# A change to a kernel

A Trainium2 kernel in raw Bass. Each change is traced through the code before it is run; then its result is given, and at the end why.

## The inputs

The reference program's inputs, by name, type and shape:

~~~text
x: float32 [32, 128, 128]
itok_B_0_8: int32 [32]
fside_Bx8_0: float32 [32, 8]
condB_sharedgateprob: float32 [32]
L0_cond_W1: float32 [10, 128, 32]
L0_cond_b1: float32 [10, 32]
L0_cond_W2: float32 [10, 32, 128]
L0_cond_b2: float32 [10, 128]
L0_cond_gamma: float32 [10, 128]
L0_cond_beta: float32 [10, 128]
L0_attn_W_in: float32 [4, 512, 128]
L0_attn_conv_w: float32 [4, 256, 4]
L0_attn_conv_b: float32 [4, 256]
L0_attn_W_x: float32 [4, 40, 256]
L0_attn_W_dt: float32 [4, 256, 8]
L0_attn_b_dt: float32 [4, 256]
L0_attn_A_log: float32 [4, 256, 16]
L0_attn_Dp: float32 [4, 256]
L0_attn_W_out: float32 [4, 128, 256]
L0_attn_ln_w: float32 [4, 128]
L0_attn_ln_b: float32 [4, 128]
L0_cond2_Wg: float32 [8, 128, 512]
L0_cond2_Wu: float32 [8, 128, 512]
L0_cond2_Wd: float32 [8, 512, 128]
L0_cond2_Sg: float32 [128, 512]
L0_cond2_Su: float32 [128, 512]
L0_cond2_Sd: float32 [512, 128]
L0_ffn_wg: float32 [128, 8]
L0_ffn_w_gate: float32 [8, 128, 512]
L0_ffn_w_down: float32 [8, 512, 128]
~~~

## The kernel

This version passes the check below. Parts that the changes do not touch are left out, as marked.

~~~python
import concourse.bass as bass
from concourse import mybir
from contextlib import ExitStack
NSEQ, T, D = 32, 128, 128
NL, DI, NS, NTAP = 4, 256, 16, 4
DTR = 8
NX = 2 * NS + DTR
G = 4
NG = NSEQ // G
TOK = G * T
NH = DI // 128
NIT = NL * NG
# ... lines 13 to 15 left out
NE, F, NF = 8, 512, 4
NE1 = NE + 1
CAP = 2 * NSEQ * T // NE
NSLOT = NE * CAP
NCH = CAP // 128
EPS = 1e-5
CR = 8
NDA, NHB, NGB, NDB = 4, 4, 4, 2
NK = NS // 2
NSTEP = NH * NK
ROUND = NG // 2
NPR = NS // 4
NST = NE1 * NF
NB = NE1
NDF = NG // 2
NDT = NG - NDF
NSTR = NDF * NST + NB
FIRST = NL * ROUND - 1
RING0 = FIRST - 2
# ... lines 35 to 47 stand in the diff
V_AT = [7, 9, 11, 13, 15, 17, 19, 20, 21]
D_AT = [9, 10, 12, 14, 16, 18, 20, 21, 22]
T_AT, X_AT = 2, 7
P_SUM = 11
PAIRED = [0, 2, 3, 5, 7, 8, 9, 13, 14, 15]
LNEXP = "natural_log_exp_and_others"
FAR = 65536.0
RW = D + 4
f32, bf16, i32, u32 = mybir.dt.float32, mybir.dt.bfloat16, mybir.dt.int32, mybir.dt.uint32
ALU, ACT, AX = mybir.AluOpType, mybir.ActivationFunctionType, mybir.AxisListType
ds = bass.ds
def layer(t):
# ... lines 60 to 72 stand in the diff
def stream(at, i, k):
    return [NB * v + m for v in range(NDF * NF + 1) for m in range(NB) if NSTEP * (FIRST + v) + at[m] == NSTEP * i + k]
def openings(at, i, k, lead):
    return [n // NF for n in range(NSTR) if n % NF == 0 and NSTEP * (FIRST + n // NB) + at[n % NB] - lead == NSTEP * i + k]
def pair(i, k):
    return k if k < NK else (k - NK if i < RING0 else NSTEP - 1 - k)
def slot(i, s):
    return s if i < RING0 else (s % NPR if (i - RING0) % 2 == 0 else NPR - 1 - s % NPR)
def spreads():
    held, last, count, plan = {}, {}, {}, []
    for i in range(NIT):
        for k in range(NSTEP):
            s = pair(i, k)
            j = slot(i, s)
            if held.get(j) != (i, s):
                free = last.get(j, -1) + 1
# ... lines 89 to 91 left out
            last[j] = NSTEP * i + k
    return plan
def wave_phase(nc, A, K, M, out):
    ctx = ExitStack()
    with ctx:
# ... lines 97 to 103 left out
        h_res, ident, wbc = K["h_res"], K["ident"], K["wbc"]
# ... lines 105 to 112 left out
        vare, rstd, negm, nmr = (sb(n, [128, G]) for n in ("vare", "rstd", "negm", "nmr"))
# ... lines 114 to 117 left out
        dt = [sb(f"dt{p}", [128, NH, G, T]) for p in range(2)]
        soft = sb("soft", [128, NH, TOK])
        dtu = sb("dtu", [128, NH, TOK])
# ... lines 121 to 133 left out
        xin = soft[:, 0, :].rearrange("p (q d) -> p q d", q=G)
# ... lines 135 to 144 left out
        cw = [dtu[:, :, :].rearrange("p c t -> p (c t)")] + [b[:, :, :].rearrange("p c t -> p (c t)") for b in (u[1], sz[1])] + [dt[1][:, :, :, :].rearrange("p c q t -> p (c q t)")]
# ... lines 146 to 154 left out
        psW = ps("psW", [128, TOK])
        first_use = {"x0": dB[0][:, 0, :], "x1": dB[0][:, 1, :], "bcdt": dB[0][:, 0, :], "dt0": dB[0][:, 1, :]}
        names = ("wcur_ld wready wfree dbu da scan prod half red stat moments rs rstd_ok centred skipped par_ok kept_ok soft_ok dt_ok dtu_ok placed silu_ok "
                 "ycopied ygated gave moved cleared zero zeroed x_ld x1_ok x_st gated gfree sg_ok scaled upped acted downed sum_ok").split()
        (wcur_ld, wready, wfree, dbu, da, scan, prod, half, red, stat, moments, rs, rstd_ok, centred, skipped, par_ok, kept_ok, soft_ok, dt_ok, dtu_ok, placed, silu_ok,
         ycopied, ygated, gave, moved, cleared, zero, zeroed, x_ld, x1_ok, x_st, gated, gfree, sg_ok, scaled, upped, acted, downed, sum_ok) = (sem(n) for n in names)
        ids_ld, raw_ld, cw_ld, wo_ld, par_ld, moe_ld, cst, tapped, saved = (sem(n) for n in "ids_ld raw_ld cw_ld wo_ld par_ld moe_ld cst tapped saved".split())
        xT_up, xT_ok, hid_up, hid_ok, cond_up, cond_ok, stats_ok, var_ok, a_rs, h_ok, a_ok = (
            sem("a_" + n) for n in "xT_up xT_ok hid_up hid_ok cond_up cond_ok stats_ok var_ok rs h_ok neg".split())
        a_st, pch, half_ln, half_dt, half_dtu = (sem(n) for n in "a_st pch half_ln half_dt half_dtu".split())
        ad_ld = [sem(f"ad_ld{p}") for p in range(NAB)]
        b_ld, c_ld = ([sem(f"{n}_ld{j}") for j in range(NS // 2)] for n in "bc")
        g_ld, ud_ld = ([sem(f"{n}_ld{j}") for j in range(NXW)] for n in ("fg", "fud"))
        W = psw_uses()
        plan = spreads()
        loads = {}
        for i, k, s, j, free in plan:
            loads[i, k] = 16 * sum(1 for a, b, _, l, _ in plan if l == j and (a, b) <= (i, k))
        def tile(lo, hi, j):
            return lo[:, j, :, :] if j < NPR else hi[:, j - NPR, :, :]
        def arrived(eng, ld, i, k):
# ... lines 176 to 186 stand in the diff
        def residents(d):
            return h_res[:, G * d:G * (d + 1), :]
        def flat(d):
            return residents(d).rearrange("p q d -> p (q d)")
        def use_g(n):
            return (NST + 1) * (n // NST) + 1 + n % NST
        def use_t(d):
            return (NST + 1) * d
        def expert(n):
            return n % NST // NF, n % NF
        def bank_of(t, what):
            return first_use[what] if t == 0 and what in first_use else psW[:, :]
        with nc.Block() as block:
            @block.sync
            def _(sp):
                def load_adapter(g):
# ... lines 203 to 227 left out
                def weights(t):
                    lay, p = layer(t), t % 2
                    sp.wait_ge(wready, W["dt1", t - 1] + 1)
# ... lines 231 to 234 left out
                    sp.dma_start(wxcur[:, :, :], A["W_xT"][lay].rearrange("(c p) r -> p c r", p=128)).then_inc(wcur_ld, 16)
                    sp.dma_start(wdcur[32:32 + DTR, :], A["W_dtT"][lay]).then_inc(wcur_ld, 16)
                    sp.dma_start(diag[p][:, :, :], A["diags"][lay].rearrange("p (c d) -> p c d", c=NH)).then_inc(wcur_ld, 16)
                def keep_rows(t):
                    sp.wait_ge(wfree, W["bcdt", t] + 1)
                    sp.dma_start(A["rows"][t % 2], xd[0:2 * NS, :]).then_inc(kept_ok, 16)
                    sp.wait_ge(kept_ok, 16 * (t + 1))
                def spread(i, s, j, free):
                    for lo, hi, row, ld, freed in ((Blo, Bhi, 0, b_ld[j], scan), (Clo, Chi, NS, c_ld[j], prod)):
                        at_least(sp, freed, free)
                        sp.dma_start(tile(lo, hi, j).rearrange("p s t -> p (s t)"),
                                     A["rows"][i % 2, row + 2 * s:row + 2 * s + 2, :].rearrange("s t -> (s t)").unsqueeze(0).broadcast_to([128, 2 * TOK])).then_inc(ld, 16)
                def due(i, k):
                    now = NSTEP * i + k
                    return [(a, s, j, free) for a, b, s, j, free in plan if max(free, NSTEP * (a - 1) + 10) == now and a > 0 or a == 0 and free == now and now > 0]
                def clear(n):
# ... lines 251 to 257 stand in the diff
                    sp.dma_start(out[G * d:G * (d + 1)].rearrange("b t d -> t b d"), residents(d)).then_inc(x_st, 16)
                def load_gate(a):
                    e = a % NE1
                    if a < NXW:
                        sp.wait_ge(moved, helped(NSTEP * NIT))
                        sp.wait_ge(zeroed, 16 * 2 * NE)
                    else:
                        sp.wait_ge(gated, use_g(NF * (a - NXW) + NF - 1) + 1)
                    sp.dma_start(fwg[:, a % NXW, :], A["Wg"][e] if e < NE else A["Sg"]).then_inc(g_ld[a % NXW], 16)
                def load_updown(a):
                    e = a % NE1
                    at_least(sp, downed, NF * (a - NXW + 1))
                    sp.dma_start(fwu[:, a % NXW, :], A["Wu"][e] if e < NE else A["Su"]).then_inc(ud_ld[a % NXW], 16)
                    sp.dma_start(fwd[:, a % NXW, :, :], (A["Wd"][e] if e < NE else A["Sd"]).rearrange("(t p) d -> p t d", p=128)).then_inc(ud_ld[a % NXW], 16)
                sp.dma_start(ids[:, :], A["ids"]).then_inc(ids_ld, 16)
                sp.wait_ge(ids_ld, 16)
# ... lines 274 to 290 left out
                for i in range(NIT):
                    for k in range(NSTEP):
                        if i + 1 < NIT and k == 9:
# ... lines 294 to 296 left out
                        if k == 10 and i + 2 < NIT:
# ... lines 298 to 300 left out
                        d = (i - (FIRST - 1)) // NF
                        if i % NF == (FIRST - 2) % NF and 0 <= d + 1 <= NDF and k == 13:
                            load_x(d + 1)
                        if i % NF == (FIRST - 1) % NF and 0 <= d <= NDF and k == 2:
# ... lines 305 to 316 left out
            def _(pe):
                def turn_x(g):
# ... lines 319 to 321 left out
                    for q in range(G):
                        ins = pe.transpose(psT[g % 2][:, q * T:(q + 1) * T], xg[p][:, q, :], ident[:, :])
                    ins.then_inc(xT_up, 1)
                def hidden(g):
# ... lines 326 to 328 left out
                    for q in range(G):
                        ins = pe.matmul(psY[0:ADP, q * T:(q + 1) * T], lhsT=w12[p][:, q, 0:ADP], rhs=xT[g % 2][:, q * T:(q + 1) * T], start=True, stop=True)
                    ins.then_inc(hid_up, 1)
                def condition(g):
# ... lines 333 to 335 left out
                    for q in range(G):
                        ins = pe.matmul(dB[1][:, g % 2, q * T:(q + 1) * T], lhsT=hT[g % 2][0:ADP + 1, q * T:(q + 1) * T], rhs=w12[p][0:ADP + 1, q, ADP:ADP + D], start=True, stop=True)
                    ins.then_inc(cond_up, 1)
                def transposes(t):
                    pe.wait_ge(centred, t + 1)
                    at_least(pe, wfree, W["T", t])
                    for q in range(G):
                        ins = pe.transpose(psW[:, q * T:(q + 1) * T], xc[:, q, :], ident[:, :])
                    ins.then_inc(wready, 1)
                def pre(t, what):
                    c = int(what[-1] == "1")
                    if what == "x0":
                        pe.wait_ge(wcur_ld, 80 * t + 48)
                        if t == 0:
                            pe.wait_ge(tapped, 1)
                    if what == "bcdt":
                        pe.wait_ge(silu_ok, t + 1)
                    if t > 0 or what == "x0" or what not in first_use:
                        pe.wait_ge(wfree, W[what, t])
                    at = bank_of(t, what)
                    if what in ("x0", "x1"):
                        for k in range(NTAP):
                            ins = pe.matmul(at[:, :], lhsT=wcur[:, k, c * 128:(c + 1) * 128], rhs=xnT[:, :, k:k + T], start=(k == 0), stop=(k == NTAP - 1))
                    if what in ("z0", "z1"):
                        ins = pe.matmul(at[:, :], lhsT=wcur[:, NTAP, c * 128:(c + 1) * 128], rhs=xnT[:, :, NTAP - 1:NTAP - 1 + T], start=True, stop=True)
                    if what == "bcdt":
                        for c in range(NH):
                            ins = pe.matmul(at[0:NX, :], lhsT=wxcur[:, c, :], rhs=u[t % 2][:, c, :], start=(c == 0), stop=(c == NH - 1))
                    if what in ("dt0", "dt1"):
# ... lines 365 to 370 stand in the diff
                def sum_states(i, k):
                    n = NSTEP * i + k
                    pe.wait_ge(prod, n + 1)
                    last = 1 if i >= FIRST and k in PAIRED else 2
                    for j in range(last):
                        ins = pe.matmul(psY[:, :], lhsT=ident[:, :], rhs=gg[k % NGB][:, j, :], start=False, stop=(k % NK == NK - 1 and j == last - 1))
                    ins.then_inc(red, 1)
                def project(t):
                    pe.wait_ge(ygated, NH * (t + 1))
                    pe.wait_ge(wfree, W["outT", t])
                    if t == 0:
                        pe.wait_ge(wo_ld, 16)
                    for c in range(NH):
                        ins = pe.matmul(psW[:, :], lhsT=wo[:, layer(t) * NH + c, :], rhs=yg[t % 2][:, c, :], start=(c == 0), stop=(c == NH - 1))
                    ins.then_inc(wready, 1)
                def turn_back(t):
                    pe.wait_ge(wfree, W["out", t])
                    pe.matmul(psW[:, :], lhsT=ident[:, :], rhs=flat(group(t)), start=True, stop=False)
                    for q in range(G):
                        ins = pe.matmul(psW[:, q * T:(q + 1) * T], lhsT=yg[t % 2][:, 0, q * T:(q + 1) * T], rhs=ident[:, :], start=False, stop=(q == G - 1))
                    ins.then_inc(wready, 1)
                def transpose_x(d):
                    pe.wait_ge(x1_ok, d + 1)
                    if d == 0:
                        pe.wait_ge(scan, NSTEP * (FIRST - 1))
                    at_least(pe, gfree, use_t(d))
                    for q in range(G):
                        ins = pe.transpose(psG[:, q * T:(q + 1) * T], h_res[:, G * d + q, :], ident[:, :])
# ... lines 399 to 402 left out
                        pe.wait_ge(g_ld[e % NXW], 16 * (n // (NF * NXW) + 1))
                    pe.wait_ge(gfree, use_g(n))
                    pe.matmul(psG, lhsT=fwg[:, e % NXW, f * 128:(f + 1) * 128], rhs=flat(n // NST), start=True, stop=True).then_inc(gated, 1)
                def up(n):
                    e, f = expert(n)
                    if f == 0:
                        pe.wait_ge(ud_ld[e % NXW], 32 * (n // (NF * NXW) + 1))
                        pe.wait_ge(scaled, n // NF + 1)
                    at_least(pe, acted, n)
                    pe.matmul(psU, lhsT=fwu[:, e % NXW, f * 128:(f + 1) * 128], rhs=xw[:, e % NXW, :], start=True, stop=True).then_inc(upped, 1)
                def down(n):
                    e, f = expert(n)
                    pe.wait_ge(acted, n + 1)
                    if n % NST == 0:
                        at_least(pe, sum_ok, n // NST)
                    pe.matmul(psD[:, :], lhsT=fwd[:, e % NXW, f, :], rhs=sg[:, n % NSLG, :], start=(n % NST == 0), stop=(n % NST == NST - 1 or n == NSTR - 1)).then_inc(downed, 1)
# ... lines 419 to 426 stand in the diff
                            project(t)
                        if what == "out":
                            turn_back(t)
                        if what == "T":
                            transposes(t)
                pe.wait_ge(cst, 1)
                turn_x(0)
                hidden(0)
                condition(0)
                turn_x(1)
                hidden(1)
                turn_x(2)
                condition(1)
                hidden(2)
                transposes(0)
                condition(2)
                turn_x(3)
                pre(0, "x0")
                pre(0, "x1")
# ... lines 446 to 449 left out
                pre(0, "z0")
                pre(0, "z1")
                condition(4)
                turn_x(5)
                pre(0, "bcdt")
# ... lines 455 to 458 left out
                pre(0, "dt0")
                turn_x(7)
                condition(6)
                pre(0, "dt1")
# ... lines 463 to 465 left out
                pre(1, "x0")
                for i in range(NIT):
                    for k in range(NSTEP):
# ... lines 469 to 472 left out
                        if k == T_AT and i >= FIRST - 1 and (i - FIRST + 1) % NF == 0:
                            transpose_x((i - FIRST + 1) // NF)
# ... lines 475 to 483 left out
                for k in range(NSTEP):
                    for n in stream(U_AT, NIT, k):
                        up(n)
                    for n in stream(D_AT, NIT, k):
                        down(n)
                    if k == 2:
                        project(NIT - 1)
                    if k == 4:
                        turn_back(NIT - 1)
            @block.scalar
            def _(act):
                def copy_xT(g):
                    act.wait_ge(xT_up, g + 1)
                    at_least(act, hid_up, g - 1)
                    act.activation(xT[g % 2], psT[g % 2][:, :], ACT.Copy).then_inc(xT_ok, 1)
                def relu(g):
                    act.wait_ge(hid_up, g + 1)
                    at_least(act, cond_up, g - 1)
                    for q in range(G):
                        ins = act.activation(hT[g % 2][0:ADP, q * T:(q + 1) * T], psY[0:ADP, q * T:(q + 1) * T], ACT.Relu, bias=w12[g % NAB][0:ADP, q, ADP + D:ADP + D + 1])
                    ins.then_inc(hid_ok, 1)
                def first_u(c):
                    act.wait_ge(wready, W[f"x{c}", 0] + 1)
                    act.activation(u[0][:, c, :], bank_of(0, f"x{c}"), ACT.Silu, bias=parc[:, 2 + c:3 + c]).then_inc(wfree, 1)
                def first_z(c):
                    act.wait_ge(wready, W[f"z{c}", 0] + 1)
                    act.activation(sz[0][:, c, :], psW[:, :], ACT.Silu).then_inc(wfree, 1)
                def first_rows():
                    act.wait_ge(wready, W["bcdt", 0] + 1)
                    act.activation(xd[0:NX, :], bank_of(0, "bcdt")[0:NX, :], ACT.Copy).then_inc(wfree, 1)
                def first_step(c):
                    act.wait_ge(wready, W[f"dt{c}", 0] + 1)
                    act.activation(dt[0][:, c, :, :].rearrange("p q t -> p (q t)"), bank_of(0, f"dt{c}"), ACT.Relu, bias=parc[:, 4 + c:5 + c])
                    act.activation(soft[:, c, :], bank_of(0, f"dt{c}"), ACT.Abs, bias=parc[:, 4 + c:5 + c]).then_inc(wfree, 1)
                def first_softplus(c):
                    act.wait_ge(wfree, W[f"dt{c}", 0] + 1)
                    act.activation(soft[:, c, :], soft[:, c, :], ACT.Exp, scale=-1.0).then_inc(half_ln, 1)
                    act.wait_ge(half_ln, 2 * c + 1)
                    act.activation(soft[:, c, :], soft[:, c, :], ACT.Ln, bias=1.0).then_inc(half_ln, 1)
                def centre(t):
                    act.wait_ge(rstd_ok, t + 1)
                    if t > 0:
                        act.wait_ge(wready, W["T", t - 1] + 1)
                    for q in range(G):
                        ins = act.activation(xc[:, q, :], h_res[:, group(t) * G + q, :], ACT.Identity, scale=rstd[:, q:q + 1], bias=nmr[:, q:q + 1])
                    ins.then_inc(centred, 1)
                def pre(t, what):
                    c, p, lay = int(what[-1] == "1"), t % 2, layer(t)
                    if what == "params":
                        if t > 0:
                            act.wait_ge(wfree, W["dt1", t - 1] + 1)
                        at_least(act, da, NSTEP * (t - 1))
                        act.activation(parc[:, :], par[:, lay, :], ACT.Copy)
                        act.activation(Acur[p][:, :], negA[:, lay, :], ACT.Copy).then_inc(par_ok, 1)
                        act.wait_ge(par_ok, t + 1)
                    if what == "norm":
                        act.wait_ge(wready, W["T", t] + 1)
                        act.activation(xnT[:, :, NTAP - 1:NTAP - 1 + T], psW[:, :].rearrange("p (q t) -> p q t", q=G), ACT.Identity,
                                       scale=parc[:, 0:1], bias=parc[:, 1:2]).then_inc(wfree, 1)
                    if what in ("x0", "x1"):
                        act.wait_ge(wready, W[what, t] + 1)
# ... lines 545 to 548 left out
                                act.wait_ge(saved, 16 * 2 * NL)
                        act.activation(u[p][:, c, :], psW[:, :], ACT.Identity, bias=parc[:, 2 + c:3 + c]).then_inc(wfree, 1)
                    if what in ("z0", "z1"):
                        act.wait_ge(wready, W[what, t] + 1)
                        at_least(act, ygated, NH * (t - 1))
                        act.activation(sz[p][:, c, :], psW[:, :], ACT.Copy).then_inc(wfree, 1)
                    if what == "silu":
                        act.wait_ge(wfree, W["z1", t] + 1)
                        act.activation(u[p][:, :, :], u[p][:, :, :], ACT.Silu).then_inc(silu_ok, 1)
                        act.activation(sz[p][:, :, :], sz[p][:, :, :], ACT.Silu)
                        if FIRST <= t - 1:
                            silu_gates(t - 1 - FIRST)
                        act.preload_act_table_set(LNEXP)
                    if what == "bcdt":
                        act.wait_ge(wready, W["bcdt", t] + 1)
                        at_least(act, kept_ok, 16 * t)
# ... lines 565 to 571 stand in the diff
                        act.activation(soft[:, c, :], psW[:, :], ACT.Abs, bias=parc[:, 4 + c:5 + c]).then_inc(wfree, 1)
                    if what == "softplus":
                        whole = soft[:, :, :].rearrange("p c t -> p (c t)")
                        act.wait_ge(wfree, W["dt1", t] + 1)
# ... lines 576 to 581 stand in the diff
                    else:
                        act.wait_ge(dtu_ok, t + 1)
                    if t < RING0:
                        at_least(act, scan, NSTEP * (t - 1) + NK * (c + 1))
                    else:
                        act.wait_ge(dbu, made(NSTEP * t + NK * c))
                    act.activation((psT[c] if t < RING0 else psT[0])[:, :], dtu[:, c, :], ACT.Copy).then_inc(placed, 1)
                def copy_sums(i, c):
                    act.wait_ge(red, NSTEP * i + NK * (c + 1))
                    if i > 1:
                        act.wait_ge(wready, W["out", i - 2] + 1)
                    act.activation(yg[i % 2][:, c, :], psY[:, :], ACT.Copy).then_inc(ycopied, 1)
                def place_delta(t):
                    act.wait_ge(wready, W["outT", t] + 1)
                    act.activation(yg[t % 2][:, 0, :], psW[:, :], ACT.Copy).then_inc(wfree, 1)
                def added(t):
                    act.wait_ge(wready, W["out", t] + 1)
                    act.activation(flat(group(t)), psW[:, :], ACT.Copy).then_inc(wfree, 1)
                def move_given(i, k):
                    n = NSTEP * i + k
                    act.wait_ge(gave, helped(n) + 1)
                    at_least(act, scan, n + 1 - NDB)
                    act.activation(dB[k % NDB][:, :, :], given[helped(n) % 2], ACT.Copy).then_inc(moved, 1)
                def decay(i, k):
                    n, c = NSTEP * i + k, k // NK
                    if k == 0 and i == 0:
# ... lines 608 to 614 stand in the diff
                        ins = act.activation(dA[k % NDA][:, j, :, 1:T], dt[i % 2][:, c, :, 1:T], ACT.Exp, scale=Acur[i % 2][:, s:s + 1])
                    ins.then_inc(da, 1)
                def place_x(d):
                    act.wait_ge(gated, use_t(d) + 1)
                    act.wait_ge(x_st, 16 * (d + 1))
                    act.activation(flat(d), psG, ACT.Copy).then_inc(gfree, 1)
                def place_gate(n):
                    act.wait_ge(gated, use_g(n) + 1)
                    if n == 0:
                        act.wait_ge(prod, NSTEP * RING0)
                    at_least(act, downed, n + 1 - NSLG)
                    act.activation(sg[:, n % NSLG, :], psG, ACT.Copy).then_inc(gfree, 1)
                def silu_gates(v):
                    act.wait_ge(gfree, use_g(NB * v + NB - 1) + 1)
                    lo = NB * v % NSLG
                    for a, b in ((lo, min(lo + NB, NSLG)), (0, lo + NB - NSLG)):
# ... lines 631 to 633 left out
                def place_sum(d):
                    act.wait_ge(downed, NST * (d + 1))
                    act.activation(flat(d), psD[:, :], ACT.Copy).then_inc(sum_ok, 1)
# ... lines 637 to 649 left out
                centre(0)
# ... lines 651 to 655 left out
                centre(1)
                first_u(1)
                act.wait_ge(wfree, W["x1", 0] + 1)
# ... lines 659 to 669 left out
                first_step(0)
                copy_xT(7)
                first_step(1)
                relu(7)
                act.preload_act_table_set(LNEXP)
                first_softplus(0)
                first_softplus(1)
                place_dtu(0, 0)
                for i in range(NIT):
                    for k in range(NSTEP):
                        if k > 0 and assisted(i, k - 1):
                            move_given(i, k - 1)
                        for n in stream(C_AT, i, k):
                            place_gate(n)
                        if k == X_AT and i >= FIRST - 1 and (i - FIRST + 1) % NF == 0:
                            place_x((i - FIRST + 1) // NF)
# ... lines 686 to 691 stand in the diff
                                silu_gates(i - FIRST)
                                act.preload_act_table_set(LNEXP)
                            if what == "centre" and i + 2 < NIT:
                                centre(i + 2)
                            if what == "outT" and i > 0:
                                place_delta(i - 1)
                            if what == "added" and i > 0:
                                added(i - 1)
                            if what == "sums1" and i > 0:
                                copy_sums(i - 1, 1)
                            if what == "sums0":
                                copy_sums(i, 0)
                            if what == "dtu1" and i < RING0:
                                place_dtu(i, 1)
                            if what == "dtu0" and 0 < i < RING0:
                                place_dtu(i, 0)
                            if what == "turn0" and i >= RING0:
                                place_dtu(i, 0)
                            if what == "turn1" and i >= RING0:
                                place_dtu(i, 1)
                        decay(i, k)
                copy_sums(NIT - 1, 1)
                place_delta(NIT - 1)
                added(NIT - 1)
                act.wait_ge(downed, NSTR)
                act.activation(K["part"][:, :], psD[:, :], ACT.Copy).then_inc(sum_ok, 1)
            @block.vector
            def _(dve):
# ... lines 720 to 753 left out
                def first_dt(c):
                    step = dt[0][:, c, :, :].rearrange("p q t -> p (q t)")
                    dve.wait_ge(half_ln, 2 * c + 2)
                    dve.tensor_tensor(step, step, soft[:, c, :], ALU.add).then_inc(half_dt if c == 0 else dt_ok, 1)
                    dve.wait_ge(half_dt if c == 0 else dt_ok, 1)
# ... lines 759 to 761 left out
                    dve.tensor_tensor(dtu[:, c, :], step, u[0][:, c, :], ALU.mult).then_inc(half_dtu if c == 0 else dtu_ok, 1)
                def input_term(i, k):
                    n, c, s = NSTEP * i + k, k // NK, pair(i, k)
# ... lines 765 to 769 left out
                    b, free = (k % NDB, n + 1 - NDB) if i < RING0 else (0, n)
                    at_least(dve, scan, free)
                    dve.tensor_tensor(dB[b][:, :, :], (psT[c] if i < RING0 else psT[0])[:, :].unsqueeze(1).broadcast_to([128, 2, TOK]), tile(Blo, Bhi, slot(i, s)), ALU.mult).then_inc(dbu, 1)
                def scan_step(i, k):
                    n = NSTEP * i + k
                    dve.wait_ge(da, n + 1)
                    if assisted(i, k):
                        dve.wait_ge(moved, helped(n) + 1)
# ... lines 778 to 780 left out
                    b = k % NDB if i < RING0 else 0
                    dve.tensor_tensor_scan(out=hh[k % NHB][:, :, :].rearrange("p c t -> p (c t)"), data0=dA[k % NDA][:, :, :, :].rearrange("p c q t -> p (c q t)"),
                                           data1=dB[b][:, :, :].rearrange("p c t -> p (c t)"), initial=0.0, op0=ALU.mult, op1=ALU.add).then_inc(scan, 1)
                def statistics(t):
                    if t >= ROUND and layer(t) > 0:
                        dve.wait_ge(wfree, W["out", t - ROUND] + 1)
# ... lines 787 to 822 left out
                for i in range(NIT):
                    for k in range(NSTEP):
                        if k == 6 and i + 2 < NIT:
                            statistics(i + 2)
                        input_term(i, k)
                        for n in stream(V_AT, i, k - 1) if k else stream(V_AT, i - 1, NSTEP - 1):
                            act_product(n)
                        scan_step(i, k)
                for n in stream(V_AT, NIT - 1, NSTEP - 1):
                    act_product(n)
                for k in range(NSTEP):
                    for n in stream(V_AT, NIT, k):
                        act_product(n)
            @block.gpsimd
            def _(pool):
# ... lines 838 to 843 left out
                link(pool.memset(ident[:, :], 0.0))
                link(pool.affine_select(out=ident[:, :], in_=ident[:, :], compare_op=ALU.not_equal, fill=1.0,
# ... lines 846 to 861 left out
                def taps(l):
# ... lines 863 to 867 left out
                    for c in range(NH):
                        pool.tensor_scalar(diag[0][:, c, :] if l == 0 else dg[:, l, c, :], ident[:, :], par[:, l, 6 + c:7 + c], None, ALU.mult)
                    for k in range(NTAP):
                        at = cw[l][:, k * DI:(k + 1) * DI]
                        ins = pool.tensor_tensor(wcur[:, k, :] if l == 0 else at, wraw[:, l, :], at, ALU.mult)
                    ins.then_inc(tapped, 1)
                def deviation(t):
                    pool.wait_ge(moments, t + 1)
                    at_least(pool, centred, t)
                    pool.tensor_tensor(vare[:, :], mv[:, :, 1], K["eps"][:, :], ALU.add)
                    pool.tensor_scalar(negm[:, :], mv[:, :, 0], -1.0, None, ALU.mult).then_inc(rs, 1)
                    pool.wait_ge(rs, 2 * t + 1)
                    pool.tensor_tensor(rstd[:, :], vare[:, :], K["nhalf"][:, :], ALU.pow).then_inc(rs, 1)
                    pool.wait_ge(rs, 2 * t + 2)
                    pool.tensor_tensor(nmr[:, :], negm[:, :], rstd[:, :], ALU.mult).then_inc(rstd_ok, 1)
                def time_step(t):
                    pool.wait_ge(soft_ok, 2 * t)
# ... lines 885 to 891 stand in the diff
                def gate(i, c):
                    pool.wait_ge(ycopied, NH * i + c + 1)
                    pool.tensor_tensor(yg[i % 2][:, c, :], yg[i % 2][:, c, :], sz[i % 2][:, c, :], ALU.mult).then_inc(ygated, 1)
                def give(i, k):
                    n, c, s = NSTEP * i + k, k // NK, pair(i, k)
                    arrived(pool, b_ld, i, k)
                    at_least(pool, moved, helped(n) - 1)
                    pool.tensor_tensor(given[helped(n) % 2], dtu[:, c, :].unsqueeze(1).broadcast_to([128, 2, TOK]), tile(Blo, Bhi, slot(i, s)), ALU.mult).then_inc(gave, 1)
                def weigh_states(i, k):
                    n, s = NSTEP * i + k, pair(i, k)
                    pool.wait_ge(scan, n + 1)
                    arrived(pool, c_ld, i, k)
                    at_least(pool, red, n + 1 - NGB)
                    ins = pool.tensor_tensor(gg[k % NGB][:, :, :], hh[k % NHB][:, :, :], tile(Clo, Chi, slot(i, s)), ALU.mult)
                    if i >= FIRST and k in PAIRED:
                        ins.then_inc(half, 1)
                        pool.wait_ge(half, len(PAIRED) * (i - FIRST) + PAIRED.index(k) + 1)
                        ins = pool.tensor_tensor(gg[k % NGB][:, 0, :], gg[k % NGB][:, 0, :], gg[k % NGB][:, 1, :], ALU.add)
                    ins.then_inc(prod, 1)
                def add_x(d):
                    pool.wait_ge(x_ld, 16 * (d + 1))
                    pool.wait_ge(wfree, W["out", NL * ROUND - ROUND + d] + 1)
                    pool.tensor_tensor(residents(d), residents(d), xin, ALU.add).then_inc(x1_ok, 1)
                def scale(a):
# ... lines 916 to 918 left out
                    pool.tensor_tensor(xw[:, e % NXW, :].rearrange("p (q t) -> p q t", q=G), residents(d), wbc[:, e, G * d:G * (d + 1)].unsqueeze(2).broadcast_to([128, G, T]), ALU.mult).then_inc(scaled, 1)
# ... lines 920 to 931 left out
                adapter_rstd(6)
                adapter_rstd(7)
                for i in range(NIT):
                    for k in range(NSTEP):
                        weigh_states(i, k)
                        for a in GIVEN:
                            if GIVEN[a] == k and assisted(i, a):
                                give(i, a)
                        if k == 1 and i >= FIRST - 1 and (i - FIRST + 1) % NF == 0:
                            add_x((i - FIRST + 1) // NF)
                        for a in openings(U_AT, i, k, 2):
                            scale(a)
                        for what in POOL_AT.get(k, ()):
                            if what == "gate1" and i > 0:
                                gate(i - 1, 1)
                            if what == "gate0":
# ... lines 948 to 956 stand in the diff
                    for a in openings(U_AT, NIT, k, 2):
                        scale(a)
def dense_phase(nc, A, K, out):
    ctx = ExitStack()
    with ctx:
        def sb(name, shape, dt=f32):
            return ctx.enter_context(nc.sbuf_tensor(name, shape, dt))
        def sem(name):
            return ctx.enter_context(nc.semaphore("d_" + name))
        NSG, NAC = 3, 3
        DLAG = 2
        P_AT = [(10, 23)] + [(DLAG + 1, DLAG + 17)] * (NDT - 1)
        wbc, h_res, ident = K["wbc"], K["h_res"], K["ident"]
        wgu = sb("wgu", [128, NE1, 2, F])
        wdn = sb("wdn", [128, NE1, NF, D])
        xin = [sb(f"xin{p}", [128, G, D]) for p in range(2)]
        x1g = [sb(f"x1g{p}", [128, G, D]) for p in range(2)]
        x1T = [sb(f"x1T{p}", [128, G, T]) for p in range(2)]
        xw = [sb(f"xw{b}", [128, G, T]) for b in range(NXW)]
# ... lines 976 to 990 left out
        names = "x_ld0 x_ld1 x1 trans xT scaled gated upped silued acted summed sum_ok logits tokens log_ok tok_ok".split()
# ... lines 992 to 994 left out
        x1_ok, trans, xT_ok, scaled, gated, upped, silued, acted, summed, sum_ok, logits, tokens, log_ok, tok_ok = (
            Q[n] for n in ("x1 trans xT scaled gated upped silued acted summed sum_ok logits tokens log_ok tok_ok").split())
# ... lines 997 to 1001 left out
        def at_least(eng, sm, v):
            if not (isinstance(v, int) and v <= CR):
                eng.wait_ge(sm, v)
# ... lines 1005 to 1023 left out
        with nc.Block() as block:
# ... lines 1025 to 1045 left out
            def _(pool):
# ... lines 1047 to 1053 left out
                def scale(h, e):
# ... lines 1055 to 1058 left out
                    pool.tensor_tensor(xw[m % NXW][:, :, :], x_of(h),
                                       wbc[:, e, G * (NDF + h):G * (NDF + h + 1)].unsqueeze(2).broadcast_to([128, G, T]), ALU.mult).then_inc(scaled, 1)
# ... lines 1061 to 1081 left out
                pool.iota(tid_i[:, :], pattern=[[T, G]], base=0, channel_multiplier=1)
# ... lines 1083 to 1095 left out
            def _(pe):
                for sm in (trans, logits, tokens, ranked):
                    pe.sem_inc(sm, CR)
                for sm in (gated, upped, summed):
                    pe.sem_inc(sm, CR + NB)
                def transpose_x(h):
# ... lines 1102 to 1104 left out
                    for q in range(G):
                        ins = pe.transpose(psT[:, q * T:(q + 1) * T], x1g[p][:, q, :], ident[:, :])
                    ins.then_inc(trans, 1)
                def down(h, r):
# ... lines 1109 to 1111 left out
                    if h == 0 and r == first(0):
                        pe.matmul(psD[:, :], lhsT=ident[:, :], rhs=K["part"][:, :], start=True, stop=False)
# ... lines 1114 to 1117 left out
                    ins.then_inc(summed, 1)
                def post(g):
# ... lines 1120 to 1127 left out
                    for q in range(G):
                        ins = pe.transpose(psM[1][:, q * T:(q + 1) * T], h_res[:, G * g + q, :], ident[:, :])
# ... lines 1130 to 1166 left out
                for r in range(32):
                    pe.matmul(psG[r % 2][:, :], lhsT=ident[:, :], rhs=wgu[:, 0, 0, :], start=True, stop=True)
            @block.scalar
            def _(act):
# ... lines 1171 to 1173 left out
                def copy_x(h):
                    act.wait_ge(trans, CR + h)
                    at_least(act, upped, CR + NST * (h - 1))
                    act.activation(x1T[h % 2][:, :, :].rearrange("p q t -> p (q t)"), psT[:, :], ACT.Copy).then_inc(xT_ok, 1)
                def tokens_out(g):
# ... lines 1179 to 1181 left out
                    act.activation(tok[p][:, :, 0:D], psM[1][:, :].rearrange("p (q d) -> p q d", q=G), ACT.Copy).then_inc(tok_ok, 1)
# ... lines 1183 to 1185 left out
                for h in range(NDT):
# ... lines 1187 to 1197 left out
                    act.wait_ge(summed, CR + NST * (h + 1))
                    act.activation(sums(NDF + h).rearrange("p q d -> p (q d)"), psD[:, :], ACT.Copy).then_inc(sum_ok, 1)
# ... lines 1200 to 1202 left out
            def _(dve):
# ... lines 1204 to 1263 left out
                for h in range(NDT):
                    for r in range(first(h), NST):
# ... lines 1266 to 1282 left out
                        at_least(dve, summed, CR + n + 1 - NAC)
# ... lines 1284 to 1293 left out
def sparse_phase(nc, A, K, out):
    ctx = ExitStack()
    with ctx:
# ... lines 1297 to 1313 left out
        picked, homed, trans, copied, upped, gelud, downed, evac, added = (
            sem(n) for n in "picked homed trans copied upped gelud downed evac added".split())
        tokens = out.rearrange("b t d -> (b t) d")
        def at_least(eng, sm, v):
            if not (isinstance(v, int) and v <= CR):
                eng.wait_ge(sm, v)
# ... lines 1320 to 1323 left out
        with nc.Block() as block:
# ... lines 1325 to 1345 left out
            def _(pool):
                for p in range(2):
                    pool.wait_ge(K["x_st"][p], 16 * (p + 1))
                for e in range(NE):
                    pool.wait_ge(homed, e + 1)
                    if e > 0:
                        pool.wait_ge(added, 16 * NCH * e)
                    for n in range(NCH):
# ... lines 1354 to 1356 left out
                        pool.indirect_dma_start(tokens, bass.IndirectOffsetOnAxis(ap=home[e][:, n:n + 1], axis=0), eos[e % NEO][:, n, :], None,
                                                bounds_check=NSEQ * T - 1, oob_is_err=False, compute_op=ALU.add).then_inc(added, 16)
                pool.wait_ge(added, 16 * NCH * NE)
            @block.tensor
            def _(pe):
                for sm in (trans, upped, downed):
                    pe.sem_inc(sm, CR)
                def turn(e, c):
# ... lines 1365 to 1367 left out
                    for q in range(HC):
                        ins = pe.transpose(psT[c][:, q * 128:(q + 1) * 128], dx[1][p][:, HC * c + q, 0:D], K["ident"][:, :])
# ... lines 1370 to 1412 left out
            def _(dve):
# ... lines 1414 to 1433 left out
                def weigh(e, c):
                    h, p = NHT * e + c, e % NEO
                    if c == 0:
                        dve.wait_ge(homed, e + 1)
                        if e >= NEO:
                            dve.wait_ge(added, 16 * NCH * (e - NEO + 1))
# ... lines 1440 to 1459 left out
def mega(nc, A, out):
    ctx = ExitStack()
    with ctx:
        def sb(c, name, shape, dt=f32):
            return c.enter_context(nc.sbuf_tensor(name, shape, dt))
        K = {
            "h_res": sb(ctx, "h_res", [128, NSEQ, D]),
            "ident": sb(ctx, "ident", [128, 128]),
# ... lines 1468 to 1478 left out
        with ExitStack() as c2:
            M = {
# ... lines 1481 to 1483 left out
                "xnT": sb(c2, "xnT", [128, G, T + NTAP - 1]),
# ... lines 1485 to 1493 left out
def kernel(**inputs):
# ... lines 1495 to 1502 left out
    par = np.concatenate([I["L0_attn_ln_w"].T[:, :, None], I["L0_attn_ln_b"].T[:, :, None], halves(I["L0_attn_conv_b"]),
# ... lines 1504 to 1508 left out
    arrays = {
        "x": I["x"], "ids": I["itok_B_0_8"].reshape(1, NSEQ), "gateT": I["fside_Bx8_0"].T, "sgate": I["condB_sharedgateprob"].reshape(1, NSEQ),
# ... lines 1511 to 1526 left out
    out = nc.dram_tensor("out", (NSEQ, T, D), f32, kind="ExternalOutput").ap()
# ... lines 1528 to 1530 left out
~~~

## The check

Each version is built for the chip and then run in the instruction-level simulator with its race detector on. The run must end, and the outputs must be finite and agree with the reference within bounds. A version can fail by a data race, a semaphore race, a deadlock, NaN or inf, wrong values, a read of memory that it has not written, or a refusal by the build. The simulator fills memory that was never written with NaN and refuses most reads of bytes that still belong to an earlier tile. The race detector takes semaphore waits and drains, with what follows from them, as order. Queue order serves between TensorE's matmuls and transposes, except in the row-tile case below; on another engine it does not order a compute instruction's write after an earlier compute instruction's read, whatever the distance. It also counts as data races, when nothing orders them, two engines on one PSUM bank and 32-partition quadrant, reads included; two matmuls from different row tiles of one tiling mode into one bank and quadrant; and two Pool instructions in which different Q7 cores both read or both write the same 16 partitions, the cores being counted from each operand's start partition. A wait on an engine's compute instruction covers its earlier compute instructions. Most reads of SBUF or PSUM bytes last written under another tensor's name are refused, padding included.

## Change 1, to the kernel above

~~~diff
--- before.py
+++ after.py
@@ -35,13 +35,13 @@
 NSLG = NB + 4
 NXW = 3
 PRE = ("x0", "x1", "z0", "z1", "bcdt", "dt0", "dt1")
-AHEAD = {"x0": 2, "x1": 1, "z0": 1, "z1": 1, "bcdt": 1, "dt0": 1, "dt1": 1, "outT": -1, "out": -1, "T": 2}
-PE_AT = {0: ["x1"], 1: ["z0"], 2: ["z1"], 4: ["bcdt"], 6: ["dt0"], 7: ["dt1"], 8: ["outT"], 9: ["out"], 12: ["T"], 14: ["x0"]}
+AHEAD = {"x0": 2, "x1": 1, "z0": 1, "z1": 1, "bcdt": 1, "dt0": 1, "dt1": 1, "st0": 1, "st1": 1, "outT": -1, "out": -1, "T": 2}
+PE_AT = {0: ["x1"], 1: ["z0"], 2: ["z1"], 4: ["bcdt"], 6: ["dt0"], 7: ["dt1"], 8: ["outT"], 9: ["out"], 10: ["st0"], 11: ["st1"], 12: ["T"], 14: ["x0"]}
 SUM_FIRST = (15,)
 ACT_AT = {1: ["dtu0", "params", "dtu1", "norm"], 2: ["turn0"], 4: ["sums1", "x0"], 5: ["x1"], 6: ["z0"], 7: ["z1", "silu"], 8: ["bcdt"], 10: ["turn1"], 11: ["dt0"],
-          12: ["dt1", "sums0", "softplus"], 13: ["outT"], 14: ["added"], 15: ["centre"]}
-GIVEN = {4: 0, 9: 5, 13: 8}
-POOL_AT = {1: ["gate1"], 6: ["rstd"], 10: ["dt"], 11: ["dtu"], 12: ["gate0"]}
+          12: ["dt1", "sums0", "softplus"], 13: ["outT"], 14: ["added", "st0", "st1"], 15: ["centre"]}
+GIVEN = {4: 0, 9: 5, 13: 8, 15: 10}
+POOL_AT = {1: ["gate1"], 6: ["rstd"], 10: ["dt"], 11: ["dtu"], 12: ["late_dtu", "gate0"]}
 G_AT = [-11, -9, -7, -6, -5, -4, -2, 0, 1]
 C_AT = [-5, -3, -2, -1, 0, 1, 3, 5, 7]
 U_AT = [5, 7, 9, 11, 13, 15, 17, 19, 20]
@@ -60,13 +60,15 @@
     return t // ROUND % NL
 def group(t):
     return t // (NL * ROUND) * ROUND + t % ROUND
+def summed(what, t):
+    return what not in ("st0", "st1") or 1 <= t < FIRST
 def psw_uses():
     order = [("T", 0)] + [(what, 0) for what in PRE] + [("T", 1), ("x0", 1)]
     for i in range(NIT):
         for k in sorted(PE_AT):
             for what in PE_AT[k]:
                 t = i + AHEAD[what]
-                if 0 <= t < NIT:
+                if 0 <= t < NIT and summed(what, t):
                     order.append((what, t))
     order += [("outT", NIT - 1), ("out", NIT - 1)]
     return {use: n for n, use in enumerate(order)}
@@ -176,11 +178,16 @@
             if (i, k) in loads:
                 eng.wait_ge(ld[slot(i, pair(i, k))], loads[i, k])
         def assisted(i, k):
-            return i < RING0 and k in GIVEN
+            return i < RING0 and k in GIVEN and (k < 15 or i % 2 == 1)
         def helped(n):
             return sum(assisted(a // NSTEP, a % NSTEP) for a in range(n))
         def made(n):
             return n - helped(n)
+        def stepped(eng, t):
+            if 1 <= t < FIRST:
+                eng.wait_ge(wfree, W["st1", t] + 1)
+            else:
+                eng.wait_ge(dt_ok, 1 if t == 0 else t - FIRST + 2)
         def at_least(eng, sm, v):
             if v > 0:
                 eng.wait_ge(sm, v)
@@ -251,7 +258,7 @@
                     sp.wait_ge(zero, 2)
                     sp.dma_start(A["disp"][n // NE, n % NE].rearrange("(p n) d -> p (n d)", p=128), zrow).then_inc(zeroed, 16)
                 def load_x(d):
-                    sp.wait_ge(dt_ok, FIRST + NF * d)
+                    stepped(sp, FIRST + NF * d - 1)
                     sp.dma_start(xin, A["x"][G * d:G * (d + 1)].rearrange("b t d -> t b d")).then_inc(x_ld, 16)
                 def store_x(d):
                     sp.wait_ge(x1_ok, d + 1)
@@ -365,6 +372,11 @@
                         pe.wait_ge(wfree, W["bcdt", t] + 1)
                         ins = pe.matmul(at[:, :], lhsT=wdcur[32:32 + DTR, c * 128:(c + 1) * 128], rhs=xd[32:32 + DTR, :], start=True, stop=True)
                     ins.then_inc(wready, 1)
+                def add_step(t, c):
+                    pe.wait_ge(soft_ok, 2 * t)
+                    pe.wait_ge(wfree, W[f"st{c}", t])
+                    pe.matmul(psW[:, :], lhsT=ident[:, :], rhs=dt[t % 2][:, c, :, :].rearrange("p q t -> p (q t)"), start=True, stop=False)
+                    pe.matmul(psW[:, :], lhsT=ident[:, :], rhs=soft[:, c, :], start=False, stop=True).then_inc(wready, 1)
                 def skip(i, c):
                     at_least(pe, ycopied, NH * i + c)
                     pe.matmul(psY[:, :], lhsT=diag[i % 2][:, c, :], rhs=u[i % 2][:, c, :], start=True, stop=False).then_inc(skipped, 1)
@@ -419,8 +431,10 @@
                 def work(i, k):
                     for what in PE_AT.get(k, ()):
                         t = i + AHEAD[what]
-                        if not 0 <= t < NIT:
+                        if not 0 <= t < NIT or not summed(what, t):
                             continue
+                        if what in ("st0", "st1"):
+                            add_step(t, int(what[-1] == "1"))
                         if what in PRE:
                             pre(t, what)
                         if what == "outT":
@@ -565,7 +579,8 @@
                         act.activation(xd[0:NX, :], psW[0:NX, :], ACT.Copy).then_inc(wfree, 1)
                     if what in ("dt0", "dt1"):
                         act.wait_ge(wready, W[what, t] + 1)
-                        at_least(act, dt_ok, t)
+                        if t > 0:
+                            stepped(act, t - 1)
                         if c == 0 and t >= FIRST and (t - FIRST) % NF == 0:
                             act.wait_ge(x1_ok, (t - FIRST) // NF + 1)
                         act.activation(dt[p][:, c, :, :].rearrange("p q t -> p (q t)"), psW[:, :], ACT.Relu, bias=parc[:, 4 + c:5 + c])
@@ -576,6 +591,9 @@
                         act.activation(whole, whole, ACT.Exp, scale=-1.0).then_inc(soft_ok, 1)
                         act.wait_ge(soft_ok, 2 * t - 1)
                         act.activation(whole, whole, ACT.Ln, bias=1.0).then_inc(soft_ok, 1)
+                def place_step(t, c):
+                    act.wait_ge(wready, W[f"st{c}", t] + 1)
+                    act.activation(dt[t % 2][:, c, :, :].rearrange("p q t -> p (q t)"), psW[:, :], ACT.Copy).then_inc(wfree, 1)
                 def place_dtu(t, c):
                     if t == 0 and c == 0:
                         act.wait_ge(half_dtu, 1)
@@ -608,7 +626,7 @@
                         act.wait_ge(half_dt, 1)
                         act.wait_ge(h_ok, NG - 2)
                     elif k == (NK if i == 0 else 0):
-                        act.wait_ge(dt_ok, i + 1)
+                        stepped(act, i)
                     at_least(act, scan, n + 1 - NDA)
                     for j in range(2):
                         s = c * NS + 2 * pair(i, k) + j
@@ -686,6 +704,8 @@
                         if k == P_SUM and i > FIRST and (i - FIRST) % NF == 0:
                             place_sum((i - FIRST) // NF - 1)
                         for what in ACT_AT.get(k, ()):
+                            if what in ("st0", "st1") and 1 <= i + 1 < FIRST:
+                                place_step(i + 1, int(what[-1] == "1"))
                             if i + 1 < NIT:
                                 pre(i + 1, what)
                             if what == "silu" and i + 1 == NIT:
@@ -885,7 +905,8 @@
                     whole = dt[t % 2][:, :, :, :].rearrange("p c q t -> p (c q t)")
                     pool.tensor_tensor(whole, whole, soft[:, :, :].rearrange("p c t -> p (c t)"), ALU.add).then_inc(dt_ok, 1)
                 def time_input(t):
-                    pool.wait_ge(dt_ok, t + 1)
+                    stepped(pool, t)
+                    at_least(pool, gave, helped(NSTEP * t))
                     at_least(pool, placed, NH * t)
                     pool.tensor_tensor(dtu[:, :, :].rearrange("p c t -> p (c t)"), dt[t % 2][:, :, :, :].rearrange("p c q t -> p (c q t)"),
                                        u[t % 2][:, :, :].rearrange("p c t -> p (c t)"), ALU.mult).then_inc(dtu_ok, 1)
@@ -948,9 +969,9 @@
                                 gate(i, 0)
                             if what == "rstd" and i + 2 < NIT:
                                 deviation(i + 2)
-                            if what == "dt" and i + 1 < NIT:
+                            if what == "dt" and FIRST <= i + 1 < NIT:
                                 time_step(i + 1)
-                            if what == "dtu" and i + 1 < NIT:
+                            if what == ("late_dtu" if i + 1 < FIRST else "dtu") and i + 1 < NIT:
                                 time_input(i + 1)
                 gate(NIT - 1, 1)
                 for k in range(NSTEP):
~~~

### Trace

1. Hunks in order.
 - Tables: `AHEAD` and `PE_AT` gain `st0`/`st1` at PE steps 10 and 11. `ACT_AT[14]` becomes `added, st0, st1`. `GIVEN` gains `15: 10`. `POOL_AT[12]` gains `late_dtu`.
 - `summed` and `psw_uses`: the psW numbering gains two uses for t = 1..14.
 - `assisted`: step 15 is helped for odd i below 13. `stepped` is new (`wfree` or `dt_ok`).
 - `load_x`: waits through `stepped`.
 - `add_step`: PE reads `ident`, `dt`, `soft` and writes psW. `work` calls it.
 - ACT: `dt0`/`dt1` wait through `stepped`; `place_step` copies psW to `dt`; `decay` waits through `stepped`; the ACT loop calls `place_step`.
 - Pool: `time_input` waits through `stepped` and on `gave`; `time_step` runs only for t >= 15; `time_input` is at step 12 for t < 15.

2. Constants: NSTEP = 16, NK = 8, NIT = 32, FIRST = 4*4-1 = 15, RING0 = 13, NDA = NHB = NGB = 4, NDB = 2.

3. Does the psW order on ACT still match that on PE? PE in trip i: x1, z0, z1, bcdt, dt0, dt1, outT, out, st0, st1, T, x0. ACT frees: norm at 1 (T of the previous trip), x0 at 4, x1 5, z0 6, z1 7, bcdt 8, dt0 11, dt1 12, outT 13, added 14, then st0 and st1 at 14. In trip 0 there is no outT or out, and `psw_uses` skips them by `0 <= t`. The loop filters st with `1 <= i + 1 < FIRST`, the same set as `summed`. The numbering agrees.

4. Does `add_step` read finished data? It waits `soft_ok, 2 * t`. Exp brings that to 2t-1 and Ln to 2t, both on ACT, after the Relu into `dt`. Both matmuls have fp32 SBUF operands and a [128,512] output, one bank. `start=True` is on the first only, so the second accumulates. Legal, and the sum is relu plus softplus tail as before.

5. Is `dt` overwritten while PE reads it? `place_step` waits `wready` of st c, which follows the second matmul; st1 reads half 1 while ACT writes half 0, so they are disjoint. PE's st1 waits `wfree` at W["st1"], so the bank has been read out by then. `soft` is next written at `dt0` of t+1, after `stepped(act, t)`, whose increment came after PE's reads. Ordered.

6. Counts of `dt_ok`: `first_dt(1)` gives 1. `time_step` then runs for t = 15 (2), 16 (3), and so on; `stepped` waits t-15+2, which is 2 for t = 15. For t = 0 it waits 1. These match.

7. Does the new wait cycle close at steps 10 to 14? PE st0 at step 10 waits for ACT's `added` at 14. ACT gets there after decay 13, which needs scan 16i+10. PE has then issued sums up to 9 at least, so Pool is free through `red` to step 13, and DVE is free through `prod`. ACT's st1 at 14 waits for PE step 11, which needs prod of step 10, from Pool step 10. Pool stops only at step 12 in `late_dtu`. No cycle here in the printed lines; in trip 0 there is even less to wait for. The exact order in PE's loop (lines 469 to 483) is left out in part, but one step either way leaves room.

8. `dtu` reuse: `give(i, 15)` at Pool step 10 reads `dtu[:, 1, :]`; `time_input(i + 1)` at step 12 waits `gave, helped(16(i+1))`. For i = 1, `helped(32)` = 3 + 4 = 7, and all seven gives stand at or before step 10 of trip 1. The wait can be met, and it orders the overwrite after the read.

9. Does the new helped step have all three parts: the give, the move, the scan? Take i = 1, k = 15, n = 31. `assisted(1, 15)`: 1 < 13, 15 in `GIVEN`, i odd, so true. `helped(31)` = 3 (trip 0: 4, 9, 13) + 3 (trip 1: 4, 9, 13) = 6.
 Pool: at step 10 `GIVEN[15] == 10`, so `give(1, 15)` runs. It waits `moved` >= 5, that is up to (1, 9)'s index 4, which ACT moves at step 10. It raises `gave` to 7.
 DVE: `scan_step` has `if assisted(i, k): dve.wait_ge(moved, helped(n) + 1)`, a wait for `moved` >= 7.
 ACT: the mover is `if k > 0 and assisted(i, k - 1): move_given(i, k - 1)`. With k from 0 to 15, k-1 runs from 0 to 14. At k = 0 of trip 2 the test `k > 0` is false. So is `move_given(1, 15)` called anywhere else?

10. The rest of the ACT loop body is printed: `place_gate`, `place_x`, `place_sum`, the `ACT_AT` branches, `decay`. Lines 686 to 691 stand in the diff, contiguous with their neighbours. `decay` in its hunk holds waits and Exp only. No branch moves step 15. The lines left out on ACT inside this Block are prologue or helper bodies.

11. Values: `moved` after trip 1's step 14 is 6 (three per trip). The scan of n = 31 waits for 7. ACT goes on: decay(1,15), decay(2,0), which needs scan >= 33-4 = 29, available. At trip 2 step 1 ACT meets `dtu0` (scan >= 16+8 = 24, met), then `params`, then `dtu1`: `at_least(act, scan, NSTEP * (t - 1) + NK * (c + 1))` = 16+16 = 32. `scan` stands at 31, because the scan of n = 31 is the one that waits. DVE waits for `moved` from ACT, and ACT waits for `scan` from DVE. Were ACT past that, the next move (2,4) waits `scan` >= 36+1-2 = 35, also out of reach.

12. Does anything fail sooner, in trips 0 or 1? Trip 0 is even, so step 15 is unhelped. `add_step(1, c)` and `add_step(2, c)` are ordered as in steps 4 and 5. `load_x` falls in much later trips. `spread` waits are unchanged, and their counts on `scan` and `prod` do not depend on helping. `made(n)` subtracts `helped(n)`, consistent if `input_term` skips helped steps (lines 765 to 769 are left out). Nothing else turns up.

13. Weighing: the psW sum by PE looks sound, with matching order and counts. The helped step 15 is given by Pool and awaited by DVE, but no printed ACT line moves it, since `k > 0` cuts off the carry into the next trip. The mutual wait between DVE at n = 31 and ACT at trip 2 step 1 holds on every schedule. The forecast is a hang.

Verdict before the run: it deadlocks (chance of passing: 3 in 100).

### Result

The version deadlocked.

~~~text
DeadlockException: Deadlock detected!
simulate(): machine quiescent with 49 timeline(s) still parked — deadlock:
  core 0 I-11274: parked on SemWait { wait: SyncWait { sync_type: semaphore, id: 131, ant_name: Some("m_moved"), wait_mode: sem_ge_imm, wait_value: Some(7), wait_reg: None }, receive_overhead_ns: 11 }
  core 0 I-15531: parked on SemWait { wait: SyncWait { sync_type: semaphore, id: 111, ant_name: Some("m_scan"), wait_mode: sem_ge_imm, wait_value: Some(32), wait_reg: None }, receive_overhead_ns: 8 }
  core 0 I-2808: parked on SemWait { wait: SyncWait { sync_type: semaphore, id: 108, ant_name: Some("m_wfree"), wait_mode: sem_ge_imm, wait_value: Some(31), wait_reg: None }, receive_overhead_ns: 29 }
[cut]
~~~

## Trying a fix

Steps 9 to 11 found it. The wait for `m_moved` 7 is DVE's in `scan_step(1, 15)`; that for `m_scan` 32 is ACT's in `place_dtu(2, 1)`. The repair must move each odd trip's step 15 before that wait, at ACT's next k = 0. The message is cut.

~~~diff
--- before.py
+++ after.py
@@ -698,4 +698,6 @@
                         if k > 0 and assisted(i, k - 1):
                             move_given(i, k - 1)
+                        if k == 0 and i > 0 and assisted(i - 1, NSTEP - 1):
+                            move_given(i - 1, NSTEP - 1)
                         for n in stream(C_AT, i, k):
                             place_gate(n)
~~~

At trip 2 step 0 ACT waits for `gave` 7, raised at Pool step 10, and `scan` 30, which frees `dB[1]` after n = 29. It raises `moved` to 7 before `place_dtu(2, 1)`. `give(2, 9)` and `load_gate` then get their counts too. DVE's next write of `dB[1]`, at n = 33, waits for `scan` 32. The remaining risk is a race or a tight wait around the new psW sums, in left-out lines; it looks small. Chance of passing: 87 in 100.

The patched version passed the check.

The pass confirms the missing mover: the run ends with no race reported; it was not run on a chip. The patch cures the fault and keeps `15: 10`. `decay(2, 0)` itself needs `scan` 29, but now follows a move that waits for 30. The try also names the owner of the printed `m_scan` wait too firmly: Pool's `weigh_states(1, 15)` waits for `scan` 32 as well, and the cut message names no engine. That ACT waits for it too comes from the code. "must" and "each odd trip's" go too far: a move at k = 1 before `dtu1` would also serve, and only odd trips below `RING0` are helped. No other printed place needs mending.

## Why change 1 failed

The rule comes from the code: a wait needs an increment that some instruction issues, and one that the awaiting engines do not themselves hold back. Before the change `GIVEN` held steps 4, 9 and 13. Each has a successor in its own trip, at 5, 10 and 14, so `if k > 0 and assisted(i, k - 1)` reached them all. A chip would hang too (not run), since the same semaphore waits execute there. The only later increments of `moved` and `scan` stand behind those waits: the move of (2, 4) comes after `place_dtu(2, 1)` on ACT, and the scan of n = 31 comes after DVE's wait for `moved`.

The trace in hindsight. Steps 9 to 11 decided it. The message prints the two awaited values, 7 and 32; the count of 6 comes from the code.

Step 5 is false in "`soft` is next written at `dt0` of t+1". For t = 14 the next writer is `load_x(0)`, in trip 13 at step 13, through `xin`, which is `soft[:, 0, :]`. Its `stepped(sp, 14)` still orders it after the reads by PE, so the conclusion stands.

Step 7 leaned on the left-out order of PE's loop with "one step either way leaves room". Step 12 left `input_term`'s skipping open. The patched version keeps the psW sums, the late `dtu` and `made`, so its pass settles those doubts for the simulator.

To carry over. When a table entry hands one more loop step to a helper engine, check that each engine's loop issues its part for that step, above all where one engine handles step k - 1 under `k > 0` and the last step has no successor in the trip.
